# A change to a kernel

A Trainium2 kernel in raw Bass. Each change is traced through the code before it is run; then its result is given, and at the end why.

## The inputs

From the reference program:

~~~python
kernel_name = 'mk_perceiver_d1_seqx_r4_199f71'
~~~

The reference program's inputs, by name, type and shape:

~~~text
x: float32 [32, 64, 512]
ctx_2048: float32 [32, 256, 512]
mask_BxS2_bk0: bool [32, 256]
L0_attn_wq_a_w: float32 [384, 512]
L0_attn_wq_a_b: float32 [384]
L0_attn_q_norm_w: float32 [384]
L0_attn_wq_b_w: float32 [3072, 384]
L0_attn_wq_b_b: float32 [3072]
L0_attn_wkv_a_w: float32 [192, 512]
L0_attn_wkv_a_b: float32 [192]
L0_attn_kv_norm_w: float32 [128]
L0_attn_wkv_b_w: float32 [4096, 128]
L0_attn_wo_w: float32 [512, 2048]
L0_attn_wo_b: float32 [512]
L0_ffn_gate_w: float32 [512, 8]
L0_ffn_up_w: float32 [512, 2048]
L0_ffn_down_w: float32 [2048, 512]
L0_ffn_expert_weight: float32 [512, 512]
L0_ffn_ln_gamma: float32 [512]
L0_ffn_ln_beta: float32 [512]
~~~

## The kernel

This version passes the check below. Parts that the changes do not touch are left out, as marked.

~~~python
from contextlib import ExitStack
import concourse.bass as bass
from concourse import mybir
F32 = mybir.dt.float32
F32R = mybir.dt.float32r
BF16 = mybir.dt.bfloat16
U8 = mybir.dt.uint8
U16 = mybir.dt.uint16
ALU = mybir.AluOpType
ACT = mybir.ActivationFunctionType
AX_X = mybir.AxisListType.X
P = 128
BATCH, SEQ, HID, CTX = 32, 64, 512, 256
TOK = BATCH * SEQ
PAIRS = TOK // P
KH = HID // P
HEADS, QLR, KVLR, NOPE, ROPE, VD = 16, 384, 128, 128, 64, 128
KQ = QLR // P
QKD = NOPE + ROPE
ZW = QLR + KVLR + ROPE
HP = HEADS // 2
VECTORS = HEADS + KQ
# ... lines 23 to 54 left out
RAW_A, RAW_B = 2 * HEADS * P + KQ * WQ_COLS + 6 * HID, 10 * HID
OVER_X = 10
class Memory:
    def __init__(self, nc):
# ... lines 59 to 72 left out
        wq, wvo = room([P, KQ, WQ_COLS]), room([P, HEADS, HID])
# ... lines 74 to 76 left out
        self.wq_raw = self.raw[:, 2 * HEADS * P:2 * HEADS * P + KQ * WQ_COLS].rearrange("p (k n) -> p k n", k=KQ)
        self.out_raw = self.raw[:, 2 * HEADS * P + KQ * WQ_COLS:].rearrange("p (h n) -> p h n", h=HEADS)
        unit = [P, 6 * HEADS // 4 * 32]
        self.sc, self.pT_hi = at("sc", unit, base), at("pT_hi", unit, base, F32R)
        self.pT, self.pT_lo = at("pT", unit, base + room(unit)), at("pT_lo", unit, base + room(unit), F32R)
        self.oT_hi = at("oT_hi", [P, HEADS // 4, 4 * P], base + half, F32R)
        self.wq_lo = at("wq_lo", [P, KQ, WQ_COLS], base + 2 * half, F32R)
# ... lines 84 to 90 left out
        self.wq_hi = at("wq_hi", [P, KQ, WQ_COLS], ctx, F32R)
        self.wvo_hi = at("wvo_hi", [P, HEADS, HID], ctx + wq, F32R)
        a = ctx + wq + wvo
        self.after = (a, end)
# ... lines 95 to 101 left out
        quad, part, z_in = 4 * tile, KH // 2 * room([P, 4 * P]), room([P, 4, ZW + ROPE])
# ... lines 103 to 119 left out
        self.xnT = (xnT_hi, xnT_lo[:, :, 0:part // 4].rearrange("p a (k n) -> p a k n", k=KH // 2))
# ... lines 121 to 130 left out
def stage_x(nc, ctx, A, scratch, mem, banks, w):
    sb, pair = mem.rest, mem.rest.pair
    x_all = nc.alloc_sbuf_tensor_at("x_x_all", [P, PAIRS, HID], F32, offset=mem.x_tiles)
    RING = 4
# ... lines 135 to 170 left out
    s = {n: ctx.enter_context(nc.semaphore("x_" + n)) for n in (
# ... lines 172 to 175 left out
        "scored maxed exped inverted validated p_turned pT "
# ... lines 177 to 183 left out
    ZH = ZW // 2
# ... lines 185 to 194 left out
    def sync(sp):
# ... lines 196 to 199 left out
        def load_ctxT(p):
            if p >= RING:
                sp.wait_ge(s["scored"], p - RING + 1)
# ... lines 203 to 307 left out
    def scalar(act):
        a = nc.scalar
        flat = "p k n -> p (k n)"
        def norm(k, p, dst, src):
            act.wait_ge(s[f"shift{k}"], p + 1)
            act.wait_ge(s[f"turned{k}"], p)
            a.activation(dst[:], src, ACT.Identity, scale=rstd[k][:], bias=shift[k][:]).then_inc(s[f"norm{k}"], 1)
        def turned0(p):
            act.wait_ge(s["turned0"], p + 1)
            act.wait_ge(s["scored"], p)
# ... lines 318 to 323 left out
        def exp(p):
            act.wait_ge(s["maxed"], p + 1)
            act.wait_ge(s["p_turned"], p)
            act.wait_ge(s["validated"], p)
            a.activation(probs[:], b_score[:, 0:CTX], ACT.Exp, bias=negmax[:], accum_out=esum[:]).then_inc(s["exped"], 1)
        def turned_probs(p):
            act.wait_ge(s["p_turned"], p + 1)
# ... lines 331 to 365 left out
    def vector(dve):
# ... lines 367 to 386 left out
        def latent_var(p):
            dve.wait_ge(s["q_rstd"], p)
            dve.wait_ge(s["squared"], 2 * (p + 1))
            for n, width in enumerate((QLR, KVLR)):
# ... lines 391 to 401 left out
        def maximum(p):
            dve.wait_ge(s["scored"], p + 1)
            dve.wait_ge(s["validated"], p)
            v.tensor_reduce(negmax[:], b_score[:, 0:CTX], AX_X, ALU.max, negate=True).then_inc(s["maxed"], 1)
        def validate(p):
            dve.wait_ge(s["exped"], p + 1)
            v.reciprocal(rinv[:], esum[:]).then_inc(s["inverted"], 1)
            dve.wait_ge(s["inverted"], p + 1)
            dve.wait_ge(s["maxed"], p + 1)
# ... lines 411 to 419 left out
        def bias(p, par):
            for n in range(2):
# ... lines 422 to 427 left out
                cols = slice(ZH * n, ZH * n + ZH)
                v.tensor_tensor(zb[:, par, cols], b_z[n][:, 0:ZH], qkv_b[:, cols], ALU.add).then_inc(s["z_biased"], 1)
# ... lines 430 to 456 left out
    def tensor(pe):
# ... lines 458 to 470 left out
        def project(p, par):
            (xnT1_hi, xnT1_lo) = xnT1[par]
            pe.wait_ge(s["xT1_lo"], p + 1)
            if isinstance(p, int) and p == 0:
                pe.wait_ge(s["w_lo"], 1)
            for n in range(2):
                pe.wait_ge(s["z_biased"], 2 * p)
                cols = slice(ZH * n, ZH * n + ZH)
                for k in range(KH):
                    mm = mm3(nc, b_z[n][:, 0:ZH], (xnT1_hi[:, k], xnT1_lo[:, k]), (w_hi[:, k, cols], w_lo[:, k, cols]),
                             k == 0, k == KH - 1)
                mm.then_inc(s["z_made"], 1)
        def score(p):
            pe.wait_ge(s["xT0"], p + 1)
            pe.wait_ge(s["exped"], p)
# ... lines 486 to 490 left out
            for k in range(KH):
                if p == 0 and k % 2 == 0:
                    pe.wait_ge(s[f"ctxT_first{k // 2}"], 16)
                for b in range(2):
                    rows = slice(SEQ * b, SEQ * b + SEQ)
                    mm = t.matmul(b_score[rows, 0:CTX], xnT0[:, k, rows], ctxT[:, p % RING, k, CTX * b:CTX * b + CTX],
                                  start=False, stop=k == KH - 1)
            mm.then_inc(s["scored"], 1)
        def read(p):
# ... lines 500 to 503 left out
            for c in range(chunks):
                for b in range(2):
                    rows = slice(SEQ * b, SEQ * b + SEQ)
                    mm = t.matmul(b_read[rows], pT[:, c, rows], ctx_in[:, p % RING, chunks * b + c],
                                  start=c == 0, stop=c == chunks - 1)
            mm.then_inc(s["read"], 1)
        def slot(p, par):
# ... lines 511 to 519 left out
            if has(p - 3):
                project(p - 3, 1 - par)
            pe.wait_ge(s["exped"], p + 1)
            pe.wait_ge(s["pT"], p)
            turn(b_prob, probs, CTX // P).then_inc(s["p_turned"], 1)
# ... lines 525 to 529 left out
        return dict(read=read, project=project, turn1=turn1)
# ... lines 531 to 538 left out
def stage_m(nc, ctx, A, scratch, mem, banks, w, x):
    NP_COLS = HEADS * NOPE
    T4 = 4
    TT = T4 * P
    GROUPS = PAIRS // T4
    HU = 4
    UNITS = HEADS // HU
    PE_COLS = HU * ROPE
    QB = SEQ // 2
    BLOCKS = 6 * HU
    PARTS = P // QB
    def sem_set(names):
        return {n: ctx.enter_context(nc.semaphore("m_" + n)) for n in names.split()}
    wq_hi, wq_lo, wvo_hi, wvo_lo = mem.wq_hi, mem.wq_lo, mem.wvo_hi, mem.wvo_lo
    q_bias, rope_bias, ident, causal = mem.q_bias, mem.rope_bias, mem.ident, mem.causal
    load, low, sb = mem.loads, mem.low, Area(nc, "m", *mem.after)
    z_in = load("z_in", [P, T4, ZW + ROPE])
    wo_b = load("wo_b", [P, HID])
    by_sin, swapped = low("by_sin", [P, TT]), low("swapped", [P, TT])
    cos, sin = low("cos", [P, 2 * P]), low("sin", [P, 2 * P])
    tops, mx, adds, es, rs = (low(n, [P, 2, 3, HU]) for n in "tops mx adds es rs".split())
    x1 = sb("x1", [P, T4, HID])
    oT_lo = sb("oT_lo", [P, HU, TT], F32R)
    kv_hi, kv_lo = sb.pair("kv", [P, T4, KVLR])
    keys_all = sb("keys", [P, 2, T4, PARTS, QB])
    qT = sb("qT", [P, HU, TT])
    qpe = sb("qpe", [P, HU // 2, TT])
    zT_hi, zT_lo = sb.pair("zT", [P, KQ, TT])
    sc, pT, pT_hi, pT_lo, oT_hi = mem.sc, mem.pT, mem.pT_hi, mem.pT_lo, mem.oT_hi
    def by_part(name):
        return scratch[name].rearrange("(g c t k) d -> g c k t d", c=PARTS, t=T4, k=QB)
    def part(c):
        return slice(QB * c, QB * c + QB)
    z_t = by_part("z")
    z_loaded = ctx.enter_context(nc.semaphore("m_z_loaded"))
    Z_LOADS = 32 * PARTS
    def load_z(sp, g):
        for c in range(PARTS):
            sp.dma_start(z_in[part(c), :, 0:ZW], z_t[g, c]).then_inc(z_loaded, 16)
            sp.dma_start(z_in[part(c), :, ZW:ZW + ROPE], z_t[g, c][:, :, QLR + KVLR:ZW]).then_inc(z_loaded, 16)
    b_q, b_s, b_w, b_r = ([banks.z0, banks.z1], [banks.turn0, banks.free], [banks.score, banks.prob], [banks.turn1, banks.read])
# ... lines 580 to 586 stand in the diff
    SCALE = float(QKD) ** -0.5
    def slots(eng, slot):
        for n in range(UNITS):
            slot(0, n, n)
        with eng.Fori(1, GROUPS - 1) as g:
            for n in range(UNITS):
                slot(g, n, g * UNITS + n)
        for n in range(UNITS - 1):
            slot(GROUPS - 1, n, UNITS * (GROUPS - 1) + n)
    def runs(g, n, lag=0):
        if not isinstance(g, int):
            return True
        u = UNITS * g + n - lag
        return 0 <= u < UNITS * GROUPS
    def has_next(g):
        return not isinstance(g, int) or g + 1 < GROUPS
    def of_part(oT, c):
        return oT[:].rearrange("p h (t c q) -> p c t h q", t=T4, c=PARTS)[:, c]
    def sync(sp):
        def load_tables():
            sp.dma_start(cos[:], A["rope_cos_turned"]).then_inc(s["tables"], 16)
            sp.dma_start(sin[:], A["rope_sin_turned"]).then_inc(s["tables"], 16)
            sp.dma_start(wo_b[:], bcast_rows(A["L0_attn_wo_b"])).then_inc(s["tables"], 16)
        def first_z():
            for par in range(2):
                sp.wait_ge(x["s"][f"z_stored{par}"], 32)
            load_z(sp, 0)
        def store_x2(g):
            sp.wait_ge(s["x2_done"], T4 * UNITS * (g + 1))
            for c in range(PARTS):
                sp.dma_start(x2_t[g, c], x1[part(c)]).then_inc(s["x2_stored"], 16)
        def swap(u):
            for m in range(HU // 2):
                sp.wait_ge(s["by_sin"], 2 * u + m + 1)
                sp.wait_ge(s["qpe_done"], 2 * u + m)
                for quad in range(4):
                    to, of = slice(32 * quad, 32 * quad + 32), slice(32 * (quad ^ 1), 32 * (quad ^ 1) + 32)
                    sp.dma_start(swapped[to], by_sin[of]).then_inc(s["swapped"], 16)
        def load_x1(g):
            for c in range(PARTS):
                sp.dma_start(x1[part(c)], x1_t[g, c]).then_inc(s["x1_loaded"], 16)
        def slot(g, n, u, z_read):
# ... lines 629 to 636 left out
            if n == 1 and runs(g, n, UNITS):
                store_x2(g - 1)
                sp.wait_ge(s["x2_stored"], 16 * PARTS * g)
# ... lines 640 to 644 left out
    def gpsimd(pool):
# ... lines 646 to 648 left out
        for c in range(PARTS):
            rows = causal[part(c)].rearrange("p (h k) -> p h k", k=QB)
            q.affine_select(out=rows, in_=rows, compare_op=ALU.is_ge, fill=-BIG, base=0,
                            pattern=[[0, HU], [-1, QB]], channel_multiplier=1).then_inc(s["consts"], 1)
        pool.wait_ge(s["consts"], PARTS)
        def rope_add(u, m):
            pool.wait_ge(s["by_cos"], 2 * u + m + 1)
            pool.wait_ge(s["swapped"], 64 * (2 * u + m + 1))
            q.tensor_tensor(qpe[:, m], qpe[:, m], swapped[:], ALU.add).then_inc(s["qpe_done"], 1)
        def bias_x1(g):
            pool.wait_ge(s["x1_loaded"], 16 * PARTS * (g + 1))
            for j in range(T4):
                q.tensor_tensor(x1[:, j], x1[:, j], wo_b[:], ALU.add).then_inc(s["x1_biased"], 1)
        def mask(u):
            pool.wait_ge(s["s_turned"], 2 * (u + 1))
            own = sc[:].rearrange("p (b w n) -> p b w n", b=2, w=3)[:, :, 0::2]
            q.tensor_tensor(own, own, causal[:].unsqueeze(1).unsqueeze(1).broadcast_to([P, 2, 2, HU * QB]),
                            ALU.add).then_inc(s["masked"], 1)
        def norm(u):
            pool.wait_ge(s["inverted"], u + 1)
            e = sc[:].rearrange("p (n k) -> p n k", k=QB)
            q.tensor_tensor(e, e, rs[:].rearrange("p b w h -> p (b w h)").unsqueeze(2).broadcast_to([P, BLOCKS, QB]),
                            ALU.mult).then_inc(s["normed"], 1)
        def slot(g, n, u):
            if runs(g, n, 1):
                mask(u - 1)
            rope_add(u, 0)
            if runs(g, n, 1):
                norm(u - 1)
            rope_add(u, 1)
            if n == 1:
                bias_x1(g)
        def groups():
            pool.wait_ge(s["tables"], 48)
            slots(pool, slot)
        return dict(groups=groups, rope_add=rope_add, mask=mask, norm=norm)
    def scalar(act):
        a = nc.scalar
        def latent(g, j):
            act.wait_ge(s["zq_turned"], T4 * g + j + 1)
            act.wait_ge(s["q_made"], 4 * UNITS * g)
            act.wait_ge(s["rope_made"], 2 * UNITS * g)
            a.copy(zT_hi[:, :, P * j:P * j + P],
                   b_r[j % 2][:, 0:KQ * P].rearrange("p (k n) -> p k n", k=KQ)).then_inc(s["zq_hi"], 1)
        def keys(g, half, bank):
            act.wait_ge(s[f"k_turned{half}"], g + 1)
            act.wait_ge(s["scored"], UNITS * g)
            a.copy(keys_all[:, :, 2 * half:2 * half + 2].rearrange("p x j b k -> p x (j b k)"),
                   bank[:].rearrange("p (x n) -> p x n", x=2)).then_inc(s["k_done"], 1)
        def values(g):
            act.wait_ge(z_loaded, Z_LOADS * (g + 1))
            act.wait_ge(s["pv"], UNITS * g)
            a.copy(kv_hi[:], z_in[:, :, QLR:QLR + KVLR]).then_inc(s["kv_hi"], 1)
# ... lines 702 to 708 stand in the diff
            act.wait_ge(s["pv"], u)
            a.copy(pT_hi[:], pT[:]).then_inc(s["pT_hi"], 1)
        def out(u):
            act.wait_ge(s["pv"], u + 1)
            act.wait_ge(s["projected"], T4 * u)
            for c in (2, 3, 0, 1):
                a.copy(of_part(oT_hi, c), b_o[c][:].rearrange("p (t h q) -> p t h q", t=T4, h=HU)).then_inc(s["oT_hi"], 1)
        def exp(u):
            act.wait_ge(s["shifted"], u + 1)
            a.activation(sc[:], sc[:], ACT.Exp, scale=SCALE).then_inc(s["exped"], 1)
        def slot(g, n, u, values_hi):
            head = isinstance(u, int)
            if runs(g, n, 1):
                exp(u - 1)
            for h in range(HU):
                q_part(n, u, h)
            if head and u == 0:
                for j in range(2):
                    values_hi(HEADS - w.LATE + j)
            if runs(g, n, 1):
                probs(u - 1)
            if n == 3 and has_next(g):
                for j in range(2):
                    latent(g + 1, j)
            if head and u == 1:
                for j in range(2, w.LATE):
                    values_hi(HEADS - w.LATE + j)
            if n == 3 and has_next(g):
                for j in range(2, T4):
                    latent(g + 1, j)
            if runs(g, n, 1):
                out(u - 1)
            if n == 0:
                values(g)
            if n == 3 and has_next(g):
                for half in range(2):
                    keys(g + 1, half, b_w[half])
        return dict(latent=latent, keys=keys, exp=exp,
                    groups=lambda values_hi: slots(act, lambda g, n, u: slot(g, n, u, values_hi)), q_part=q_part,
                    probs=probs, out=out)
    def vector(dve):
        v = nc.vector
        def split(lo, src, hi, done):
            v.tensor_tensor(lo, src, hi.bitcast(F32), ALU.subtract).then_inc(done, 1)
        def latent(g, j):
            dve.wait_ge(s["zq_hi"], T4 * g + j + 1)
            split(zT_lo[:, :, P * j:P * j + P], b_r[j % 2][:, 0:KQ * P].rearrange("p (k n) -> p k n", k=KQ),
                  zT_hi[:, :, P * j:P * j + P], s["zq_lo"])
        def values(g):
            dve.wait_ge(s["kv_hi"], g + 1)
            split(kv_lo[:], z_in[:, :, QLR:QLR + KVLR], kv_hi[:], s["kv_lo"])
        def rotate(n, u, m):
            def times(table, dst, done):
                v.scalar_tensor_tensor(dst.rearrange("p (b q) -> p b q", b=2),
                                       b_r[m][:].rearrange("p (b q) -> p b q", b=2),
                                       rope_bias[:, HU // 2 * n + m:HU // 2 * n + m + 1],
                                       table[:].unsqueeze(1).broadcast_to([P, 2, 2 * P]), ALU.add, ALU.mult).then_inc(s[done], 1)
            dve.wait_ge(s["rope_made"], 2 * u + m + 1)
            dve.wait_ge(s["swapped"], 64 * (2 * u + m))
            times(sin, by_sin[:], "by_sin")
            dve.wait_ge(s["scored"], u)
            times(cos, qpe[:, m], "by_cos")
        def probs(u):
            dve.wait_ge(s["pT_hi"], u + 1)
            split(pT_lo[:], pT[:], pT_hi[:], s["pT_lo"])
        def out(u, half):
            for b in range(2):
                c = 2 * half + b
                dve.wait_ge(s["oT_hi"], 4 * u + 2 * (1 - half) + b + 1)
# ... lines 778 to 787 stand in the diff
            v.transpose(pT[:], sc[:]).then_inc(s["p_turned"], 1)
        def over_keys(u, own, both, op, done, behind):
            v.tensor_reduce(both[:].rearrange("p b w h -> p (b w h)"), sc[:].rearrange("p (n k) -> p n k", k=QB), AX_X, op).then_inc(s[done], 1)
            dve.wait_ge(s[done], u + 1)
            v.tensor_copy(own[:, :, 0], both[:, :, 0]).then_inc(s[behind], 1)
            v.tensor_tensor(own[:, :, 1:3], both[:, :, 1].unsqueeze(2).broadcast_to([P, 2, 2, HU]),
                            both[:, :, 2].unsqueeze(2).broadcast_to([P, 2, 2, HU]), op).then_inc(s[behind], 1)
        def shift(u):
            dve.wait_ge(s["masked"], u + 1)
            over_keys(u, mx, tops, ALU.max, "maxed", "topped")
            dve.wait_ge(s["topped"], 2 * (u + 1))
            rows = sc[:].rearrange("p (n k) -> p n k", k=QB)
            v.tensor_tensor(rows, rows, mx[:].rearrange("p b w h -> p (b w h)").unsqueeze(2).broadcast_to([P, BLOCKS, QB]),
                            ALU.subtract).then_inc(s["shifted"], 1)
        def invert(u):
            dve.wait_ge(s["exped"], u + 1)
            dve.wait_ge(s["normed"], u)
            over_keys(u, es, adds, ALU.add, "added", "totalled")
            dve.wait_ge(s["totalled"], 2 * (u + 1))
            v.reciprocal(rs[:], es[:]).then_inc(s["inverted"], 1)
        def residual(g, u, i):
            dve.wait_ge(s["projected"], T4 * u + i + 1)
            dve.wait_ge(s["x1_biased"], T4 * g + i + 1)
            if not (isinstance(u, int) and u == 0):
                dve.wait_ge(s["x2_done"], T4 * u + i - (T4 - 1))
            v.tensor_tensor(x1[:, i], b_w[i % 2][:], x1[:, i], ALU.add).then_inc(s["x2_done"], 1)
        def slot(g, n, u, values_lo, first_var):
            head = isinstance(u, int)
            def add(i):
                if runs(g, n, 2):
                    residual(g if n >= 2 else g - 1, u - 2, i)
            if runs(g, n, 1):
                shift(u - 1)
            rotate(n, u, 1)
            if runs(g, n, 1):
                invert(u - 1)
# ... lines 824 to 844 left out
            add(3)
            if head and u >= UNITS * GROUPS - 3:
                first_var(2 * (u - UNITS * GROUPS + 3) + 1)
            if runs(g, n, 1):
                out(u - 1, 1)
            turn_scores(u)
            if runs(g, n, 1):
                out(u - 1, 0)
            if n == 0:
                values(g)
            rotate((n + 1) % UNITS, u + 1, 0)
        def groups(values_lo, first_var):
            rotate(0, 0, 0)
            slots(dve, lambda g, n, u: slot(g, n, u, values_lo, first_var))
        def tables():
            dve.wait_ge(s["tables"], 48)
            dve.wait_ge(s["consts"], PARTS)
        return dict(latent=latent, groups=groups, rotate=rotate, invert=invert, probs=probs, out=out,
                    turn_scores=turn_scores, turn_probs=turn_probs, shift=shift, residual=residual, tables=tables)
    def tensor(pe):
        t_ = nc.tensor
        def turn(dst, src, n):
            for k in range(n):
                last = t_.transpose(dst[:, P * k:P * k + P], src(k), ident[:])
            return last
        def turn_latent(g, j):
            pe.wait_ge(z_loaded, Z_LOADS * (g + 1))
            if j < 2:
                pe.wait_ge(s["by_cos"], 2 * UNITS * g)
            else:
                pe.wait_ge(s["zq_lo"], T4 * g + j - 1)
            turn(b_r[j % 2], lambda k: z_in[:, j, P * k:P * k + P], KQ).then_inc(s["zq_turned"], 1)
        def turn_keys(g, half, bank):
            if not (isinstance(g, int) and g == 0):
                pe.wait_ge(s["x2_done"], T4 * (UNITS * g - 2))
            for k in range(2):
                last = turn(bank[:, 2 * P * k:2 * P * (k + 1)],
                            lambda j: z_in[:, 2 * half + j, P * (KQ + k):P * (KQ + k + 1)], 2)
            last.then_inc(s[f"k_turned{half}"], 1)
        def rope_half(g, n, u, m):
            if n == 0:
                pe.wait_ge(s["zq_lo"], T4 * (g + 1))
            if not (isinstance(u, int) and u < 2):
                pe.wait_ge(s["oT_lo"], 4 * (u - 2) + m + 1)
            elif u == 1:
                pe.wait_ge(s["by_cos"], m + 1)
            first = NP_COLS + PE_COLS * n + P * m
            cols = slice(first, first + P)
            for k in range(KQ):
                mm = mm3(nc, b_r[m][:], (wq_hi[:, k, cols], wq_lo[:, k, cols]), (zT_hi[:, k], zT_lo[:, k]), k == 0, k == KQ - 1)
            mm.then_inc(s["rope_made"], 1)
        def q_unit(g, n, u):
            for h in range(HU):
                if h < 2:
                    if isinstance(u, int) and u == 0:
                        pe.wait_ge(s["k_done"], h + 1)
                    if not (isinstance(u, int) and u < 2):
                        pe.wait_ge(s["oT_lo"], 4 * (u - 2) + 2 + h + 1)
                    elif u == 1:
                        pe.wait_ge(s["q_done"], 2 + h + 1)
                else:
                    pe.wait_ge(s["q_done"], 4 * u + h - 1)
                cols = slice(NOPE * (HU * n + h), NOPE * (HU * n + h) + NOPE)
                for k in range(KQ):
                    mm = mm3(nc, b_q[h % 2][:], (wq_hi[:, k, cols], wq_lo[:, k, cols]), (zT_hi[:, k], zT_lo[:, k]),
                             k == 0, k == KQ - 1)
                mm.then_inc(s["q_made"], 1)
        def project(n, u, i):
            pe.wait_ge(s["oT_lo"], 4 * u + 4)
            pe.wait_ge(s["x2_done"], T4 * u + i - 1 if not isinstance(u, int) or T4 * u + i else 0)
            tok = slice(P * i, P * i + P)
            for h in range(HU):
                head = HU * n + 2 * (h % 2) + h // 2
                mm = mm3(nc, b_w[i % 2][:], (oT_hi[:, h, tok], oT_lo[:, h, tok]), (wvo_hi[:, head], wvo_lo[:, head]),
                         h == 0, h == HU - 1)
            mm.then_inc(s["projected"], 1)
        def weigh(g, u, last=False):
            pe.wait_ge(s["kv_lo"], g + 1)
            if not last:
                pe.wait_ge(s["q_done"], 4 * (u + 2))
                pe.wait_ge(s["by_cos"], 2 * (u + 2))
            pe.wait_ge(s["pT_lo"], u + 1)
            for b in range(2):
                for n, (kv, p) in enumerate(((kv_hi, pT_lo), (kv_lo, pT_hi), (kv_hi, pT_hi))):
                    for k in range(2):
                        cols = slice(2 * P * b + P * k, 2 * P * b + 2 * P)
                        of = slice(3 * P * b + 2 * P * k, 3 * P * b + 2 * P + P * k)
                        for c in range(PARTS):
                            mm = t_.matmul(b_o[c][:, cols], kv[part(c), 2 * b + k], p[part(c), of],
                                           start=n == 0 and k == 0, stop=n == 2 and k == 1)
            mm.then_inc(s["pv"], 1)
        def scores(g, u):
            pe.wait_ge(s["q_done"], 4 * (u + 1))
# ... lines 938 to 962 stand in the diff
            def project_tile(i):
                if runs(g, n, 2):
                    project(before(2)[1], u - 2, i)
            head = isinstance(u, int)
            q_unit(g, n, u)
            if n == 0 and runs(g, n, 2):
                pe.wait_ge(s["k_done"], 2 * (g + 1))
            if head and u == 0:
                for j in range(2):
                    fill_values(HEADS - w.LATE + j)
            if head and u == 2:
                pe.wait_ge(w.s["lo"], w.FILLS)
            project_tile(0)
            if n == 3 and has_next(g):
                turn_latent(g + 1, 0)
            project_tile(1)
            if n == 3 and has_next(g):
                turn_latent(g + 1, 1)
            if head and u == 1:
                for j in range(2, w.LATE):
                    fill_values(HEADS - w.LATE + j)
            project_tile(2)
            if n == 3 and has_next(g):
                turn_latent(g + 1, 2)
                turn_latent(g + 1, 3)
            project_tile(3)
            if runs(g, n, 1):
                if n == 3 and has_next(g):
                    pe.wait_ge(s["zq_lo"], T4 * (g + 2))
                weigh(before(1)[0], u - 1)
            scores(g, u)
            if n == 3 and has_next(g):
                for half in range(2):
# ... lines 996 to 1006 stand in the diff
    R = 4
    KEY_FILLS = HEADS // R * KQ
    FILLS = KEY_FILLS + HEADS
    ROPE_ROUNDS = 2
    QUERY_LOADS = 6
    RAW_LOADS = QUERY_LOADS
    LATE = 5
    def __init__(self, nc, ctx, A, mem, banks):
        self.nc, self.A, self.mem, self.banks = nc, A, mem, banks
        self.vec_rows, self.vec_cols = mem.vec_rows, mem.vec_cols
        self.b_col, self.q_norm = self.vec_cols[:, 0:HEADS], self.vec_cols[:, HEADS:]
        self.s = {n: ctx.enter_context(nc.semaphore("w_" + n)) for n in
                  "vec_loaded keys_loaded raw_loaded last_loaded turned cols filled hi lo biased q_bias rope".split()}
    def bank(self, f):
        late = f - (self.FILLS - self.LATE)
        if late >= 0:
            return (self.banks.score, self.banks.prob)[late % 2]
        return self.banks.ring[f % self.R]
    def key_cols(self, f):
        first = f // self.KQ_FILLS * self.R * NOPE
        return slice(first, first + self.R * NOPE)
    def rope_cols(self, n):
        width = HEADS * ROPE // self.ROPE_ROUNDS
        return slice(HEADS * NOPE + width * n, HEADS * NOPE + width * n + width)
    KQ_FILLS = KQ
    def load_vectors(self, sp):
        sp.dma_start(self.vec_rows[:], self.A["vectors"]).then_inc(self.s["vec_loaded"], 16)
    def load_raw(self, sp, first, n, done):
        sp.dma_start(self.mem.raw[:, first:first + n], self.A["attn_raw"][:, first:first + n]).then_inc(self.s[done], 16)
    def load_keys(self, sp):
        self.load_raw(sp, 0, HEADS * P, "keys_loaded")
    def load_queries(self, sp, c):
        n = KQ * WQ_COLS // self.QUERY_LOADS
        self.load_raw(sp, 2 * HEADS * P + n * c, n, "raw_loaded")
    def load_values(self, sp):
        self.load_raw(sp, HEADS * P, HEADS * P, "last_loaded")
        out = 2 * HEADS * P + KQ * WQ_COLS
# ... lines 1044 to 1050 left out
    def fill_bias(self, pe, first, behind):
        pe.wait_ge(self.s["keys_loaded"], 16)
        pe.wait_ge(self.s["cols"], 2)
        for j in range(first, behind):
            mm = self.nc.tensor.matmul(self.banks.free[:, j:j + 1], self.mem.keys_raw[:, j], self.b_col[:, j:j + 1],
                                       start=True, stop=True)
        if behind == HEADS:
            mm.then_inc(self.s["biased"], 1)
    def columns(self, dve):
        dve.wait_ge(self.s["turned"], 1)
        self.nc.vector.tensor_copy(self.mem.rope_bias[:], self.banks.free[:, VECTORS:VECTORS + HP]).then_inc(self.s["cols"], 1)
        self.nc.vector.tensor_copy(self.vec_cols[:], self.banks.free[:, 0:VECTORS]).then_inc(self.s["cols"], 1)
    def tensor(self, pe):
        t, s, mem = self.nc.tensor, self.s, self.mem
        def fill_keys(f):
# ... lines 1066 to 1072 left out
            k, first = f % KQ, f // KQ * self.R
            for j in range(self.R):
                mm = t.matmul(self.bank(f)[:, NOPE * j:NOPE * j + NOPE],
                              mem.wq_raw[:, k, NOPE * (first + j):NOPE * (first + j) + NOPE],
                              mem.keys_raw[:, first + j], start=True, stop=True)
            mm.then_inc(s["filled"], 1)
# ... lines 1079 to 1085 left out
    def scalar(self, act):
        a, s, mem = self.nc.scalar, self.s, self.mem
        def keys_hi(f):
            act.wait_ge(s["cols"], 2)
            act.wait_ge(s["filled"], f + 1)
            a.activation(mem.wq_hi[:, f % KQ, self.key_cols(f)], self.bank(f)[:], ACT.Copy,
                         scale=self.q_norm[:, f % KQ:f % KQ + 1]).then_inc(s["hi"], 1)
# ... lines 1093 to 1096 left out
    def vector(self, dve):
        v, s, mem = self.nc.vector, self.s, self.mem
        def keys_lo(f):
            dve.wait_ge(s["hi"], f + 1)
            k, cols = f % KQ, self.key_cols(f)
            v.scalar_tensor_tensor(mem.wq_lo[:, k, cols], self.bank(f)[:], self.q_norm[:, k:k + 1], mem.wq_hi[:, k, cols].bitcast(F32),
# ... lines 1103 to 1111 left out
    def gpsimd(self, pool):
        g, s, mem = self.nc.gpsimd, self.s, self.mem
        def rope_scaled(n):
            pool.wait_ge(s["raw_loaded"], 16 * self.RAW_LOADS)
            pool.wait_ge(s["cols"], 2)
            raw = mem.wq_raw[:, :, self.rope_cols(n)]
            g.tensor_tensor(raw, raw, self.q_norm.unsqueeze(2).broadcast_to([P, KQ, HEADS * ROPE // self.ROPE_ROUNDS]),
# ... lines 1119 to 1127 left out
def stage_f(nc, ctx, A, scratch, out, mem, banks, m):
    T4 = 4
    TT = T4 * P
    GROUPS = PAIRS // T4
    LAST = GROUPS - 1
    HALF = HID // 2
# ... lines 1134 to 1173 left out
    AT = {name: c for c, name in enumerate(ORDER)}
# ... lines 1175 to 1255 left out
    def scalar(act):
# ... lines 1257 to 1281 left out
        def weigh(g, j):
# ... lines 1283 to 1287 left out
        def chunk(g, c):
            relu(g, c)
            h_round(g, c)
            if c in EXPERT:
                weigh(g, EXPERT[c])
# ... lines 1293 to 1302 left out
    def vector(dve):
# ... lines 1304 to 1321 left out
        def turned(g, j):
            dve.wait_ge(s["xT_hi"], T4 * g + j + 1)
            tok = slice(P * j, P * j + P)
# ... lines 1325 to 1387 left out
    def tensor(pe):
# ... lines 1389 to 1398 left out
        def up(g, c):
# ... lines 1400 to 1406 left out
            cols = slice(P * c, P * c + P)
            for n in range(KH):
                mm = mm3(nc, bank_u(k)[:], (up_hi[:, n, cols], up_lo[:, n, cols]),
                         (xnT_hi[:, n], xnT_lo[:, n // 2, n % 2]), n == 0, n == KH - 1)
            mm.then_inc(s["up"], 1)
        def expert(g, j):
# ... lines 1413 to 1416 left out
            cols = slice(P * j, P * j + P)
            for k in range(KH):
                mm3(nc, b_e[:, 0:NEXP + HALF], (xnT_hi[:, k, cols], xnT_lo[:, k // 2, k % 2, cols]),
                    (ex_hi[:, k, 0:NEXP + HALF], ex_lo[:, k, 0:NEXP + HALF]), k == 0, k == KH - 1)
            for k in range(KH):
                mm = mm3(nc, b_g[:, 0:HALF], (xnT_hi[:, k, cols], xnT_lo[:, k // 2, k % 2, cols]),
                         (ex_hi[:, k, NEXP + HALF:], ex_lo[:, k, NEXP + HALF:]), k == 0, k == KH - 1)
            mm.then_inc(s["expert"], 1)
        def down(g, c, j):
            slot = (KI * g + c) % 6
            cols = slice(P * j, P * j + P)
            return mm3(nc, b_d[j][:], (hT_hi[slot][:, cols], hT_lo[slot][:, cols]), (down_hi[:, c], down_lo[:, c]),
                       c == 0, c == KI - 1)
        def down_step(g, c):
# ... lines 1431 to 1435 left out
            for j in range(T4):
                if g and c == 0:
                    pe.wait_ge(s["summed"], T4 * (g - 1) + j + 1)
                mm = down(g, c, j)
            mm.then_inc(s["down"], 1)
# ... lines 1441 to 1446 left out
        def tail(g):
            if g == 0:
                pe.wait_ge(s["w_lo"], AT["down3"] + 1)
            for j in range(T4):
                if g < LAST:
                    turn(g + 1, j)
                for c in range(KI - LAG, KI):
                    if j == 0:
                        pe.wait_ge(s["h_lo"], KI * g + c + 1)
                    mm = down(g, c, j)
                mm.then_inc(s["down"], 1)
# ... lines 1458 to 1464 left out
def program(nc, A, scratch, out):
    with ExitStack() as ctx:
# ... lines 1467 to 1472 left out
        G, U = PAIRS // 4 - 1, HEADS * PAIRS // 16 - 1
        block = ctx.enter_context(nc.Block())
        @block.sync
        def _(sp):
# ... lines 1477 to 1489 left out
            sp.wait_ge(M["s"]["q_made"], 4 * (U + 1))
# ... lines 1491 to 1530 left out
        def _(act):
# ... lines 1532 to 1565 left out
            for half in range(2):
                m["keys"](0, half, M["b_q"][half])
# ... lines 1568 to 1600 left out
        def _(dve):
# ... lines 1602 to 1622 left out
            x["latent_var"](L)
            for f in range(8, 10):
                w["keys_lo"](f)
            x["latent_kv"](L, L % 2)
            for f in range(10, weights.KEY_FILLS):
                w["keys_lo"](f)
            for j in range(8):
                w["values_lo"](j)
            m["latent"](0, 0)
            m["latent"](0, 1)
            w["values_lo"](8)
            m["latent"](0, 2)
            m["latent"](0, 3)
            for j in range(9, HEADS - weights.LATE):
                w["values_lo"](j)
            m["tables"]()
            dve.wait_ge(weights.s["q_bias"], 1)
            f = F["vector"](dve)
            m["groups"](w["values_lo"], lambda j: f["first_var"](0, j))
            m["shift"](U - 1)
            dve.wait_ge(M["s"]["x1_biased"], PAIRS)
            f["norm0"](0, 0)
            m["invert"](U - 1)
            m["rotate"](3, U, 1)
            m["turn_probs"](U - 1)
            f["turned"](0, 0)
            f["norm0"](0, 1)
            m["residual"](G, U - 2, 0)
            f["turned"](0, 1)
            f["norm0"](0, 2)
            m["residual"](G, U - 2, 1)
            m["probs"](U - 1)
            f["turned"](0, 2)
            f["norm0"](0, 3)
            m["residual"](G, U - 2, 2)
            f["turned"](0, 3)
            m["residual"](G, U - 2, 3)
            f["split_weights"](0)
            m["out"](U - 1, 1)
            m["turn_scores"](U)
            m["out"](U - 1, 0)
            f["split_weights"](1)
            m["residual"](G, U - 1, 0)
            m["shift"](U)
            m["residual"](G, U - 1, 1)
            m["invert"](U)
            m["residual"](G, U - 1, 2)
            f["split_weights"](2)
            m["turn_probs"](U)
            f["split_weights"](3)
            f["square"](0, 0)
            m["residual"](G, U - 1, 3)
            m["probs"](U)
            f["square"](0, 1)
            m["out"](U, 1)
            m["out"](U, 0)
            f["square"](0, 2)
            m["residual"](G, U, 0)
            f["split_weights"](4)
            for i in range(1, 4):
                m["residual"](G, U, i)
            for c in range(3, 16):
                f["chunk"](0, c)
                if 4 <= c < 12:
                    f["split_weights"](c + 1)
            f["tail"](0)
            f["groups"]()
        @block.tensor
        def _(pe):
            x, w, m = X["tensor"](pe), weights.tensor(pe), M["tensor"](pe)
            x["turn1"](L - 1)
            x["project"](L - 2, L % 2)
            x["read"](L)
            w["fill_keys"](0)
            w["fill_keys"](1)
            x["project"](L - 1, 1 - L % 2)
            w["fill_keys"](2)
            x["turn1"](L)
            w["fill_keys"](3)
            x["project"](L, L % 2)
            w["fill_keys"](4)
            w["fill_keys"](5)
            for f in range(6, weights.KEY_FILLS):
                w["fill_keys"](f)
            for j in range(8):
                w["fill_values"](j)
            m["turn_latent"](0, 0)
            m["turn_latent"](0, 1)
            pe.wait_ge(X["s"]["z_biased"], 2 * PAIRS)
            for half in range(2):
                m["turn_keys"](0, half, M["b_q"][half])
            w["fill_values"](8)
            m["turn_latent"](0, 2)
            m["turn_latent"](0, 3)
            for j in range(9, HEADS - weights.LATE):
                w["fill_values"](j)
            pe.wait_ge(weights.s["rope"], weights.ROPE_ROUNDS + 2)
            m["rope_half"](0, 0, 0, 0)
            m["rope_half"](0, 0, 0, 1)
            pe.wait_ge(weights.s["rope"], 3 * weights.ROPE_ROUNDS)
            pe.wait_ge(weights.s["lo"], weights.FILLS - weights.LATE)
            m["groups"](w["fill_values"])
            f = F["tensor"](pe)
            m["q_unit"](G, 3, U)
            pe.wait_ge(M["s"]["s_turned"], 2 * U)
            f["turn"](0, 0)
            m["project"](1, U - 2, 0)
            f["turn"](0, 1)
            m["project"](1, U - 2, 1)
            pe.wait_ge(M["s"]["by_cos"], 2 * (U + 1))
            f["turn"](0, 2)
            m["project"](1, U - 2, 2)
            f["turn"](0, 3)
            m["project"](1, U - 2, 3)
# ... lines 1737 to 1743 stand in the diff
            m["project"](2, U - 1, 3)
            pe.wait_ge(F["s"]["relu"], 2)
            m["weigh"](G, U, last=True)
            f["up"](0, 2)
            for i in range(4):
                m["project"](3, U, i)
            for c in range(3, 16):
                f["chunk"](0, c)
            f["tail"](0)
            f["groups"]()
_INS = ["x", "mask_BxS2_bk0", "L0_attn_wo_b", "L0_ffn_gate_w", "L0_ffn_up_w", "L0_ffn_down_w", "L0_ffn_expert_weight", "L0_ffn_ln_gamma",
        "L0_ffn_ln_beta"]
def rope_tables():
    import numpy as np
    inv = (1.0 / np.float32(10000.0) ** (np.arange(0, ROPE, 2, dtype=np.float32) / np.float32(ROPE))).astype(np.float32)
    f = np.arange(SEQ, dtype=np.float32)[:, None] * inv[None, :]
    cos, sin = np.cos(f).astype(np.float32), np.sin(f).astype(np.float32)
    return np.concatenate([cos, cos], 1), np.concatenate([-sin, sin], 1)
def rope_tables_turned():
    import numpy as np
    cos, sin = rope_tables()
    return (np.tile(np.concatenate([t, t], 1).T.reshape(P, 2, 1, SEQ // 2), (1, 1, 4, 1)).reshape(P, 2 * P) for t in (cos, -sin))
def picks():
    import numpy as np
    one = 0x3F80
    rows = np.zeros((BATCH, TOK), np.uint16)
    rows[np.arange(TOK) // SEQ, np.arange(TOK)] = one
    return rows
def laid_out(inputs):
    import numpy as np
    ctx = np.asarray(inputs["ctx_2048"])
    q_b = np.asarray(inputs["L0_attn_wq_b_w"]).reshape(HEADS, QKD, QLR)
    kv_b = np.asarray(inputs["L0_attn_wkv_b_w"]).reshape(HEADS, 2, NOPE, KVLR)
    wo = np.asarray(inputs["L0_attn_wo_w"])
    q_bias = np.asarray(inputs["L0_attn_wq_b_b"]).reshape(HEADS, QKD)
    rows = np.concatenate([inputs["L0_attn_wq_a_b"], inputs["L0_attn_wkv_a_b"], inputs["L0_attn_kv_norm_w"]])
    return {
        "small": np.concatenate([np.concatenate([np.concatenate(rope_tables(), 1)] * 2, 0), np.tile(rows, (P, 1))], 1),
        "vectors": np.concatenate([q_bias[:, 0:NOPE], np.asarray(inputs["L0_attn_q_norm_w"]).reshape(KQ, P),
# ... lines 1783 to 1786 left out
        "attn_raw": np.concatenate([
            kv_b.transpose(2, 1, 0, 3).reshape(P, 2 * HEADS * KVLR),
            np.concatenate([q_b[:, 0:NOPE].transpose(1, 2, 0).reshape(NOPE, KQ, P, HEADS).transpose(0, 1, 3, 2).reshape(P, KQ, HEADS * P),
                            q_b[:, NOPE:].reshape(HEADS * ROPE, KQ, P).transpose(2, 1, 0)], 2).reshape(P, KQ * WQ_COLS),
            wo.reshape(HID, HEADS, VD).transpose(2, 1, 0).reshape(P, HEADS * HID)], 1),
    }
def kernel(**inputs):
# ... lines 1794 to 1803 left out
    out = nc.dram_tensor("out_dram", (BATCH, SEQ, HID), F32, kind="ExternalOutput").ap()
# ... lines 1805 to 1809 left out
~~~

## The check

Each version is built for the chip and then run in the instruction-level simulator with its race detector on. The run must end, and the outputs must be finite and agree with the reference within bounds. A version can fail by a data race, a semaphore race, a deadlock, NaN or inf, wrong values, a read of memory that it has not written, or a refusal by the build. The simulator fills memory that was never written with NaN and refuses most reads of bytes that still belong to an earlier tile.

## Change 1, to the kernel above

~~~diff
--- before.py
+++ after.py
@@ -580,7 +580,7 @@
     b_o = b_q + b_r
     s = sem_set("x1_loaded x1_biased tables x2_stored setup consts "
                 "zq_turned zq_hi zq_lo k_turned0 k_turned1 k_done kv_hi kv_lo rope_made by_sin swapped by_cos "
-                "qpe_done q_made q_done scored s_turned masked maxed topped shifted exped added totalled inverted normed p_turned "
+                "qpe_done q_made q_done half_scored scored s_turned masked maxed topped shifted exped added totalled inverted normed p_turned "
                 "pT_hi pT_lo "
                 "pv oT_hi oT_lo projected x2_done")
     x1_t, x2_t = by_part("x1"), by_part("x2")
@@ -702,7 +702,7 @@
         def q_part(n, u, h):
             act.wait_ge(s["q_made"], 4 * u + h + 1)
             act.wait_ge(s["scored"], u)
-            a.activation(qT[:, h], b_q[h % 2][:], ACT.Identity,
+            a.activation(qT[:, 2 * (h % 2) + h // 2], b_q[h % 2][:], ACT.Identity,
                          bias=q_bias[:, HU * n + h:HU * n + h + 1]).then_inc(s["q_done"], 1)
         def probs(u):
             act.wait_ge(s["p_turned"], u + 1)
@@ -778,10 +778,8 @@
                 split(of_part(oT_lo, c), b_o[c][:].rearrange("p (t h q) -> p t h q", t=T4, h=HU), of_part(oT_hi, c), s["oT_lo"])
         def turn_scores(u):
             dve.wait_ge(s["scored"], u + 1)
-            to = sc[:].rearrange("p (w n) -> p w n", w=6)
-            for h in range(2):
-                v.transpose(to[:, :, P // 2 * h:P // 2 * h + P // 2],
-                            b_s[h][:, 0:3 * P].rearrange("p (w n) -> p w n", w=6)).then_inc(s["s_turned"], 1)
+            for b in range(2):
+                v.transpose(sc[:, 3 * P * b:3 * P * b + 3 * P], b_s[b][:, 0:3 * P]).then_inc(s["s_turned"], 1)
         def turn_probs(u):
             dve.wait_ge(s["normed"], u + 1)
             dve.wait_ge(s["pv"], u)
@@ -938,25 +936,25 @@
             pe.wait_ge(s["qpe_done"], 2 * (u + 1))
             pe.wait_ge(s["k_done"], 2 * (g + 1))
             pe.wait_ge(s["s_turned"], 2 * u)
-            W = HU // 2 * QB
-            def cols(b, k):
-                return slice(3 * W * b + 2 * W * k, 3 * W * b + 2 * W + W * k)
-            def queries(q, b, k, c):
-                return q.rearrange("p m (t c q) -> p c t m q", t=T4, c=PARTS)[:, c, 2 * b + k:2 * b + 2]
             for b in range(2):
                 for k in range(2):
-                    for h in range(2):
-                        for c in range(PARTS):
-                            t_.matmul(b_s[h][part(c), cols(b, k)], keys_all[:, 0, 2 * b + k, c], queries(qT[:, h::2], b, k, c),
-                                      start=b == 0 and k == 0, stop=False)
-            for b in range(2):
-                for k in range(2):
-                    for h in range(2):
-                        for c in range(PARTS):
-                            of = slice(SEQ * h, SEQ * h + SEQ)
-                            mm = t_.matmul(b_s[h][part(c), cols(b, k)], keys_all[of, 1, 2 * b + k, c], queries(qpe[of], b, k, c),
-                                           start=False, stop=b == 1 and k == 1)
-            mm.then_inc(s["scored"], 1)
+                    for c in range(PARTS):
+                        t_.matmul(b_s[b][part(c), 2 * P * k:2 * P + P * k], keys_all[:, 0, 2 * b + k, c], queries(qT[:], b, k, c),
+                                  start=k == 0, stop=False)
+            rope_scores((0, 1)).then_inc(s["half_scored"], 1)
+        def queries(q, b, k, c):
+            return q.rearrange("p m (t c q) -> p c t m q", t=T4, c=PARTS)[:, c, 2 * b + k:2 * b + 2]
+        def rope_scores(heads):
+            for k in range(2):
+                for c in range(PARTS):
+                    for b, h in enumerate(heads):
+                        of = slice(SEQ * h, SEQ * h + SEQ)
+                        to = b_s[b][part(c), 0:3 * P].rearrange("p (w h n) -> p h w n", w=3, h=2)[:, h, 2 * k:2 + k]
+                        mm = t_.matmul(to, keys_all[of, 1, 2 * b + k, c], queries(qpe[of], b, k, c), start=False, stop=heads[0] == 1 and k == 1)
+            return mm
+        def scores_end(u):
+            pe.wait_ge(s["half_scored"], u + 1)
+            rope_scores((1, 0)).then_inc(s["scored"], 1)
         def slot(g, n, u, fill_values):
             def before(lag):
                 return (g, n - lag) if n >= lag else (g - 1, n - lag + UNITS)
@@ -996,11 +994,12 @@
                     turn_keys(g + 1, half, b_w[half])
             ahead = (g, n + 1) if n < 3 else (g + 1, 0)
             rope_half(*ahead, u + 1, 0)
+            scores_end(u)
             rope_half(*ahead, u + 1, 1)
         def groups(fill_values):
             slots(pe, lambda g, n, u: slot(g, n, u, fill_values))
         return dict(turn_latent=turn_latent, turn_keys=turn_keys, rope_half=rope_half, groups=groups, q_unit=q_unit,
-                    project=project, weigh=weigh, scores=scores)
+                    project=project, weigh=weigh, scores=scores, scores_end=scores_end)
     return dict(sync=sync, gpsimd=gpsimd, scalar=scalar, vector=vector, tensor=tensor, s=s, b_q=b_q,
                 ALL=UNITS * GROUPS, X2_STORES=16 * PARTS)
 class Weights:
@@ -1737,7 +1736,9 @@
             pe.wait_ge(F["s"]["xT_lo"], 4)
             m["weigh"](G, U - 1)
             m["scores"](G, U)
-            for i in range(3):
+            m["project"](2, U - 1, 0)
+            m["scores_end"](U)
+            for i in range(1, 3):
                 m["project"](2, U - 1, i)
             f["up"](0, 0)
             f["up"](0, 1)
~~~

### Trace

1. The hunks, in order:
   - Semaphore list: adds `half_scored` to stage m's set.
   - `q_part`: head h is now written to `qT` slot `2 * (h % 2) + h // 2` instead of slot h.
   - `turn_scores`: two transposes, one per `b_s[b]` (banks turn0 and free), each writing 384 contiguous columns of `sc`. There are still two `s_turned` increments.
   - `scores`: bank index changes from head parity to b. The unrotated part is one matmul per (b, k, c) over four heads. `rope_scores((0, 1))` increments `half_scored`, and the new `scores_end` runs `rope_scores((1, 0))` and increments `scored`.
   - PE `slot`: `scores_end(u)` stands between the two `rope_half` calls, and is exported.
   - PE tail: `project(2, U - 1, 0)`, then `scores_end(U)`, then projects 1 and 2.

2. Semaphore and slot order. `half_scored` is one more semaphore, created by the same `sem_set`, and its only waiter is `scores_end`. The slot map sends h = 0, 1, 2, 3 to 0, 2, 1, 3, so `qT` holds heads 0, 2, 1, 3. `project` uses `head = HU * n + 2 * (h % 2) + h // 2`, which reads slots 0..3 as heads 0, 2, 1, 3. The old `turn_scores` put b_s[0] (`qT[:, h::2]`, heads 0 and 2) in columns 0..63 of each block and heads 1 and 3 in 64..127. The order inside `sc` is therefore unchanged. The write still waits `scored >= u`, so unit u-1's reads of `qT` are over.

3. Shapes of the unrotated part. k=0: out columns 0..255, queries t = 2b..2b+1, 2 x 4 x 32 = 256. k=1: out columns 256..383, one t, 128. Both fit a 512-column bank. Does `start=k == 0` wipe anything needed? The Trainium skill's PSUM page says a first_mm clears the bits of the bank in the written quadrants. For each c, k=0 comes first in that bank and quadrant, and k=1 with start False finds clear bits and overwrites. The later rope matmuls find the bits set and add. Closed.

4. Shapes of the rope part. `to` is `p h w n` indexed at h with w from 2k to 2+k: k=0 gives [32, 2, 64], k=1 gives [32, 1, 64]. Queries give t x 2 x 32: 128 and 64 elements. `rope_half` m covers two heads of 64 rows, so `qpe[of, m]` is head 2m + h. The h half of each w block is heads h and h+2, matching the slots of step 2. The w stride is 128 inside one partition, a legal free-dimension step.

5. Row tiles. `qpe[0:64]` and `qpe[64:128]` are different row tiles, and the PSUM page warns that two of them writing one bank and quadrant together collide. Does that occur? In the first half bank 0 takes rows 0..63 and bank 1 takes rows 64..127; in the second the pairing is swapped. `scores_end` begins with `pe.wait_ge(s["half_scored"], u + 1)`, which the last first-half matmul meets, and matmuls complete in program order by the tensor engine page. The first half is finished before the swap. Closed.

6. `turn_scores`. Each transpose is [128, 384] fp32 from one bank into `sc[:, 384b:384b+384]`, one PSUM input each, 32-wide blocks. It waits `scored >= u + 1`, which now comes after both rope halves. `mask` waits 2(u+1) `s_turned`, the same count.

7. Loop, u = 0. PE runs `scores(0, 0)`, `rope_half(0, 1, 1, 0)`, `scores_end(0)`. Can `rope_half` block before `scored` reaches 1? It waits `by_cos >= 1`, supplied by DVE's `rotate(0, 0, 0)` before the slots, whose own wait is `scored >= 0`. No block. `rope_half(..., 1)` waits `by_cos >= 2`, from `rotate(n, u, 1)` early in DVE slot 0.

8. Loop, middle, u = 6. `rope_half` for unit 7, m = 0, waits `oT_lo >= 4 * 5 + 1 = 21`. DVE slot 6 runs `out(u - 1, 1)` for unit 5 first, giving 21 and 22, then `turn_scores(6)`, then `out(5, 0)`, giving 23 and 24. The wait asks only for 21, ahead of the DVE wait for `scored >= 7`. The in-slot projects ask for `oT_lo >= 4 * 4 + 4 = 20`, finished by slot 5. No cycle.

9. Loop with n = 3, u = 7. ACT `keys(2, half, ...)` waits `scored >= 8` before overwriting `keys_all`, and that count now includes the second half's reads. `rope_half(2, 0, 8, 0)` waits `zq_lo >= 12`, already awaited before `weigh`, and `oT_lo >= 25`, from `out(6, 1)`, before `turn_scores(7)`. `turn_keys` precedes it and needs only unit 5's residuals. Closed.

10. PE tail, with numbers. PAIRS = 16, HEADS = 16, so U = 15. PE issues `weigh(G, 14)`, `scores(G, 15)`, then `project(2, 14, 0)`, then `scores_end(15)`. `project` opens with `pe.wait_ge(s["oT_lo"], 4 * u + 4)`: at u = 14 that is 60. Who supplies 57 to 60? `out(u, half)` loops `for b in range(2)` with one `split(..., s["oT_lo"])` each, so two per call. The DVE tail has:
    - `m["out"](U - 1, 1)`: 57 and 58.
    - `m["turn_scores"](U)`: `dve.wait_ge(s["scored"], u + 1)`, that is 16.
    - `m["out"](U - 1, 0)`: 59 and 60.

    `scored` rises by one per unit, in `scores_end` only; after units 0..14 it is 15. The sixteenth increment is in `scores_end(15)`, behind `project(2, 14, 0)` in PE's stream.

11. Can the cycle be escaped? PE waits for `oT_lo` 60 with the value at 58. DVE waits for `scored` 16 with the value at 15. Each engine has its own instruction stream, and the semaphore wait holds what stands behind it in program order. The printed `oT_lo` increments are all in DVE's `out`. In the old tail `scored` was incremented inside `scores(G, U)`, before any `project(2, ...)`, so the DVE wait passed and 60 was reached. The swapped half now sits behind that project, and no timing can change it.

12. Remaining places: projects 1 and 2, `up(0, 0)` and the last `weigh` stand behind the stuck PE instruction. The wait lines at the top of `up` are left out, but are never reached. ACT's `out(14)` order (2, 3, 0, 1) only helps supply 57 and 58; the remaining two need DVE.

13. Weighing. The layout, accumulation bits, row-tile separation and loop waits of steps 2 to 9 hold, so execution should run through the looped units and into the final unit. There PE waits in `project(2, 14, 0)` for an `out` half that DVE places after `turn_scores(15)`, while `turn_scores(15)` waits for `scores_end(15)` behind that project. This circular wait holds on every schedule and is the only fault found. The forecast is a deadlock in the tail.

Verdict before the run: it deadlocks (chance of passing: 3 in 100).

### Result

The version deadlocked.

~~~text
DeadlockException: Deadlock detected!
simulate(): machine quiescent with 16 timeline(s) still parked — deadlock:
  core 0 I-1341: parked on SemWait { wait: SyncWait { sync_type: semaphore, id: 199, ant_name: Some("m_s_turned"), wait_mode: sem_ge_imm, wait_value: Some(32), wait_reg: None }, receive_overhead_ns: 35 }
  core 0 I-2545: parked on SemWait { wait: SyncWait { sync_type: semaphore, id: 203, ant_name: Some("m_shifted"), wait_mode: sem_ge_imm, wait_value: Some(16), wait_reg: None }, receive_overhead_ns: 8 }
  core 0 I-4779: parked on SemWait { wait: SyncWait { sync_type: semaphore, id: 198, ant_name: Some("m_scored"), wait_mode: sem_ge_imm, wait_value: Some(16), wait_reg: None }, receive_overhead_ns: 7 }
[cut]
~~~

## Trying a fix

Step 10 found it: the `m_scored` wait for 16 is `turn_scores(15)`; `m_s_turned` 32 and `m_shifted` 16 are `mask(15)` and `exp(15)` behind it. The message is cut before any `oT_lo` line. `scores_end(U)` must precede `project(2, U - 1, 0)`.

~~~diff
--- before.py
+++ after.py
@@ -1737,6 +1737,6 @@
             m["weigh"](G, U - 1)
             m["scores"](G, U)
+            m["scores_end"](U)
             m["project"](2, U - 1, 0)
-            m["scores_end"](U)
             for i in range(1, 3):
                 m["project"](2, U - 1, i)
~~~

`scores_end(U)` now waits only for `half_scored` 16, which the matmul just before it supplies. Then `scored` reaches 16, `turn_scores(15)` and `out(14, 0)` run, and `project(2, 14, 0)` gets its 60. The row tiles remain separated by that wait. The remaining risk is a value fault in the new score layout, or a tail fault in left-out lines that the deadlock hid; the traced shapes and head order speak against the first. Chance of passing: 92 in 100.

The patched version passed the check.

The run confirms that the tail ends with `scores_end(U)` ahead of `project(2, U - 1, 0)`, with outputs in bounds; the patched version was not run on a chip. The patch cures the fault. It gives up, for the last unit only, the project between the two score halves. Moving `m["out"](U - 1, 0)` ahead of `m["turn_scores"](U)` on DVE would also break the cycle by the printed waits, so "must precede" in the try is too strong.

## Why change 1 failed

The deciding rule is the code's wait order. The Trainium skill's architecture page gives each engine its own instruction stream, synchronised only by semaphores, so a wait that cannot be met holds everything behind it, and a chip would hang too (not run).

The trace in hindsight. The forecast was right, and by the real cause; step 10 decided it, and step 11's values, 58 and 15, recount correctly. Step 12 is wrong that ACT's `out(14)` "only helps supply 57 and 58": its four `oT_hi` copies feed all four splits, so 59 and 60 lack only DVE's turn. Step 7 gives `scored >= 0` as the only wait of `rotate(0, 0, 0)`; it also waits for `rope_made` 1, which the `rope_half(0, 0, 0, 0)` ahead of `groups` supplies. Neither slip touches the verdict. The deadlock left the numerical claims of steps 2 to 4 untested; the patched version keeps that layout and agrees with the reference within bounds, which supports them. The left-out waits in `up` did not matter.

To carry over. When a semaphore increment moves later in one engine's stream, past an instruction with its own wait, check in the hand-written tail as well as the loop that whatever meets that wait does not stand, directly or through other engines, behind a wait for the moved increment.
